# A change to a kernel

A Trainium2 kernel in raw Bass. Each change is traced through the code before it is run; then its result is given, and at the end why.

## The inputs

From the reference program:

~~~python
kernel_name = 'mk_seq_preln_d1_jaxref_r4_ec02d0'
~~~

The reference program's inputs, by name, type and shape:

~~~text
L0_attn_x: float32 [8, 1024, 256]
L0_attn_w_qkv: float32 [768, 256]
L0_attn_w_out: float32 [256, 256]
L0_attn_b_out: float32 [256]
L0_ffn_norm1_w: float32 [256]
L0_ffn_norm2_w: float32 [256]
L0_ffn_Wq: float32 [256, 256]
L0_ffn_Wdkv: float32 [128, 256]
L0_ffn_Wuk: float32 [256, 128]
L0_ffn_Wuv: float32 [256, 128]
L0_ffn_Wo: float32 [256, 256]
L0_ffn_ln_g: float32 [128]
L0_ffn_ln_b: float32 [128]
L0_ffn_gate_w: float32 [4, 256]
L0_ffn_gate_b: float32 [4]
L0_ffn_W1: float32 [4, 1024, 256]
L0_ffn_b1: float32 [4, 1024]
L0_ffn_W2: float32 [4, 256, 1024]
L0_ffn_b2: float32 [4, 256]
~~~

## The kernel

This version passes the check below. Parts that the changes do not touch are left out, as marked.

~~~python
from contextlib import ExitStack
import concourse.bass as bass
from concourse import mybir
P = 128
D = 256
HEADS, HD = 16, 16
LAT = 128
EXPERTS, HID = 4, 1024
B, T = 8, 1024
TT = T // P
DC = D // P
HC = HID // P
HALF = 512
GROUP = 4
GROUPS = HEADS // GROUP
VC = P // GROUP
PARTS = 3
TERMS = [(0, 0), (1, 0), (2, 0), (0, 1), (1, 1), (0, 2)]
STACK = len(TERMS) * HD
SCALE = 1.0 / 4.0
MASKED = -1e30
SLOTS = 3
F32 = mybir.dt.float32
BF16 = mybir.dt.bfloat16
ALU = mybir.AluOpType
ACT = mybir.ActivationFunctionType
AX_X = mybir.AxisListType.X
STEPS = []
# ... lines 29 to 32 left out
NSTEP = len(STEPS)
NALL = GROUPS * NSTEP
# ... lines 35 to 41 left out
        half = STEPS[i][0]
# ... lines 43 to 58 left out
def closes(s):
    i = s % NSTEP
    return i == NSTEP - 1 or STEPS[i + 1][0] != STEPS[i][0]
UNITS = [("q", 0), ("k", 0), ("q", 1), ("k", 1)]
NU = len(UNITS)
SCHED = [attention_schedule(0), attention_schedule(1)]
def plan_slots():
    uses = [("xt", 0, c) for c in range(DC)]
    uses += [("proj", 0, 0), ("proj", 0, 1)]
    for u in range(NU):
        uses.append(("swap", 0, u))
        if u + 2 < NU:
            uses.append(("proj", 0, u + 2))
    uses += [("v", 0, h) for h in range(2)]
    uses += [x for x in SCHED[0] if x[0] in ("num", "den")]
    uses += [("yt", 0, c) for c in range(DC)] + [("op", 0, h) for h in range(2)]
    uses += [("xt", 1, c) for c in range(DC)]
    uses += [("lat",), ("proj", 1, 0), ("proj", 1, 2), ("lt",), ("swap", 1, 0), ("swap", 1, 2)]
    uses += [("proj", 1, 1), ("proj", 1, 3), ("swap", 1, 1), ("swap", 1, 3)]
    uses += [("v", 1, h) for h in range(2)]
    uses += [x for x in SCHED[1] if x[0] in ("num", "max")]
    uses += [("yt", 1, c) for c in range(DC)] + [("op", 1, h) for h in range(2)]
    uses += [("xt", 2, c) for c in range(DC)]
    uses += [("gate",), ("oht",)] + [("b2", h) for h in range(2)]
    for e in range(EXPERTS):
        uses += [("h", e, h, n) for h in range(2) for n in range(HC // 2)]
        uses += [("y", e, h) for h in range(2)]
    return {key: n for n, key in enumerate(uses)}
ORDER = [[0, 1, 2, 3], [0, 2, 1, 3]]
SLOT = plan_slots()
BANK = {x: n for n, x in enumerate(x for a in range(2) for x in SCHED[a] if x[0] in ("ot", "mx"))}
HALVES = {x: n for n, x in enumerate(("pv", a, s) for a in range(2) for s in range(NALL) if closes(s))}
def jobs_before(a, n, rotated):
    return 2 * n + rotated if a == 0 else 2 * NU + n
def build(nc, x, wqkv, wout, bout, norms, wq, wdkv, wuk, wuv, wo, lnp, gate, gate_b, w1, b1, w2, b2,
          cos, sin, perm, ident_f, ident_b, mask_b, out):
    scratch = nc.dram_tensor("head_parts", (6, HEADS, PARTS, HD, T), BF16, kind="Internal").ap()
    max_scratch = nc.dram_tensor("max_parts", (2, PARTS, GROUP, T), BF16, kind="Internal").ap()
    with ExitStack() as ctx:
        def sb(name, shape, dt=F32):
            return ctx.enter_context(nc.sbuf_tensor(name, shape, dt))
        def sem(name):
            return ctx.enter_context(nc.semaphore(name))
        slots = [ctx.enter_context(nc.psum_tensor(f"slot{i}", [P, 2 * HALF], F32)) for i in range(SLOTS)]
        o_bank = ctx.enter_context(nc.psum_tensor("o_bank", [P, HALF], F32))
        t_bank = ctx.enter_context(nc.psum_tensor("t_bank", [P, HALF], F32))
# ... lines 105 to 113 left out
        gate_b_sb = sb("gate_b_sb", [P, EXPERTS])
        norms_sb = sb("norms_sb", [P, 2, DC])
        ln_sb = sb("ln_sb", [P, 2])
        b1_sb = sb("b1_sb", [P, EXPERTS, HC])
        b2_sb = sb("b2_sb", [EXPERTS, D])
        cos_sb = sb("cos_sb", [P, 2, T])
        sin_sb = sb("sin_sb", [P, 2, T])
        perm_sb = sb("perm_sb", [P, 2, P])
        idf = sb("idf", [P, P])
        idb = sb("idb", [P, P], BF16)
        mask_sb = sb("mask_sb", [P, 2, P], BF16)
        xs = sb("xs", [P, TT, D])
        xn = sb("xn", [P, TT, D])
        zs = sb("zs", [P, TT, D])
        xt = sb("xt", [P, DC, T])
        tmp = sb("tmp", [P, 4 * T])
# ... lines 130 to 135 left out
        plain = sb("plain", [P, 2, 2, GROUP * T], BF16)
        turned = sb("turned", [P, 2, 2, GROUP * T], BF16)
        prob = sb("prob", [P, 2, GROUP * HALF])
# ... lines 139 to 149 left out
        top = sb("top", [P, TT])
        onehot = sb("onehot", [P, TT, EXPERTS])
        oht = sb("oht", [EXPERTS, T])
        hidden = [prob[:, :, :].rearrange("p a n -> p (a n)"), tmp[:, :]]
        expert = [plain[:, i].rearrange("p a n -> p (a n)").bitcast(F32) for i in range(2)]
        s_const = sem("s_const")
        values_padded = sem("values_padded")
        ones_written = sem("ones_written")
# ... lines 158 to 163 left out
        normed = sem("normed")
# ... lines 165 to 168 left out
        onehot_ready = sem("onehot_ready")
        parts_out = [sem(f"parts_out{i}") for i in range(2)]
        stack_in = [sem(f"stack_in{i}") for i in range(2)]
        pv_done = sem("pv_done")
# ... lines 173 to 177 left out
        max_out = sem("max_out")
        max_in = [sem(f"max_in{i}") for i in range(2)]
        xr_done = sem("xr_done")
        w_landed = [sem(f"w_landed{i}") for i in range(2)]
        out_done = sem("out_done")
        in_loop = ([x_landed, v_step, var_ready, std_ready, normed, bias_added, cos_done,
                    rot_done, split_done, onehot_ready, pv_done, o_filled, o_drained, t_filled, t_drained,
                    max_split, max_out, xr_done, out_done] + slot_filled + slot_drained
                   + parts_out + stack_in + max_in + w_landed)
        def filled(eng, key):
            n = SLOT[key]
            eng.wait_ge(slot_filled[n % SLOTS], n // SLOTS + 1)
            return slots[n % SLOTS]
        def wait_drained(eng, key):
            n = SLOT[key]
            eng.wait_ge(slot_drained[n % SLOTS], n // SLOTS + 1)
        def drained(key):
            return slot_drained[SLOT[key] % SLOTS]
        consts = [(wqkv_sb, wqkv), (wout_sb, wout), (wq_sb, wq), (wdkv_sb, wdkv), (wuk_sb, wuk), (wuv_sb, wuv),
                  (wo_sb, wo), (gate_sb, gate), (bout_sb, bout), (gate_b_sb, gate_b), (norms_sb, norms),
                  (ln_sb, lnp), (b1_sb, b1), (b2_sb, b2), (cos_sb, cos), (sin_sb, sin), (perm_sb, perm),
                  (idf, ident_f), (idb, ident_b), (mask_sb, mask_b)]
        with nc.Block(no_gpsimd_drain=True) as block:
            @block.sync
            def _(sp):
                for dst, src in consts:
                    sp.dma_start(dst[:], src).then_inc(s_const, 16)
                sp.wait_ge(s_const, 16 * len(consts))
            @block.vector
            def _(dve):
                nc.vector.memset(vs[:], 0.0).then_inc(values_padded, 1)
                dve.wait_ge(values_padded, 1)
                nc.vector.memset(vs[:, :, :, HD:HD + 1], 1.0).then_inc(values_padded, 1)
                dve.wait_ge(values_padded, 2)
            @block.gpsimd
            def _(pool):
                for par in range(2):
                    nc.gpsimd.memset(turned[STACK:STACK + PARTS, par, 1, :], 1.0).then_inc(ones_written, 1)
                pool.wait_ge(ones_written, 2)
        with nc.Fori(0, B, 1) as b:
            with nc.Block(no_gpsimd_drain=True) as block:
                x_b = x[bass.ds(b, 1)].rearrange("b (t p) d -> p (b t) d", p=P)
                out_b = out[bass.ds(b, 1)].rearrange("b (t p) d -> p (b t) d", p=P)
                @block.sync
                def _(sp):
                    sp.dma_start(xs[:], x_b).then_inc(x_landed, 16)
                    def store_parts(a, n, rotated):
                        tensor, blk = UNITS[ORDER[a][n]]
                        job = jobs_before(a, n, rotated)
                        row = 4 * a + 2 * rotated * (1 - a) + (tensor == "k")
                        sp.wait_ge(split_done, job + 1)
                        for t in range(PARTS):
                            sp.dma_start(scratch[row, 8 * blk:8 * blk + 8, t],
                                         parts[:, job % 2, t, :]).then_inc(parts_out[job % 2], 16)
                    def load_stack(dst, row, g, side, par):
                        h0 = GROUP * g
                        at = 0
# ... lines 235 to 240 left out
                    def load_group(a, g):
                        par = g % 2
                        if a == 0:
                            if g >= 2:
                                sp.wait_ge(pv_done, NSTEP * (g - 1))
                            for par_out in range(2):
                                sp.wait_ge(parts_out[par_out], 16 * PARTS * (2 if g < 2 else 4))
                            for side in range(2):
                                load_stack(plain[:, par, side], side, g, side, par)
                                load_stack(turned[:, par, side], 2 + side, g, side, par)
                        else:
                            sp.wait_ge(pv_done, NSTEP * (GROUPS + g - 1))
                            for par_out in range(2):
                                sp.wait_ge(parts_out[par_out], 16 * PARTS * 6)
                            for side in range(2):
                                load_stack(turned[:, par, side], 4 + side, g, side, par)
# ... lines 257 to 263 left out
                        store_parts(0, n, 1)
                    load_group(0, 2)
                    load_group(0, 3)
                    def load_expert(e):
                        sp.dma_start(expert[e % 2][:, 0:DC * HID], w1[e]).then_inc(w_landed[e % 2], 16)
                        sp.dma_start(expert[e % 2][:, DC * HID:], w2[e]).then_inc(w_landed[e % 2], 16)
                    sp.wait_ge(pv_done, NALL)
                    load_expert(0)
                    load_expert(1)
                    for n in range(4):
                        store_parts(1, n, 1)
                    def move_max(g):
                        par = g % 2
                        sp.wait_ge(max_split, g + 1)
                        for t in range(PARTS):
                            sp.dma_start(max_scratch[par, t].rearrange("j (r n) -> (j r) n", n=P),
                                         mpart[:, t, :]).then_inc(max_out, 16)
                        sp.wait_ge(max_out, 16 * PARTS * (g + 1))
                        sp.dma_start(turned[STACK:STACK + PARTS, par, 0, :].rearrange("p (h n) -> p h n", h=GROUP),
                                     max_scratch[par]).then_inc(max_in[par], 16)
                    load_group(1, 0)
                    load_group(1, 1)
# ... lines 286 to 288 left out
                    move_max(2)
                    load_group(1, 3)
                    move_max(3)
                    for e in range(2, EXPERTS):
                        wait_drained(sp, ("y", e - 2, 1))
                        load_expert(e)
                    for h in range(2):
                        wait_drained(sp, ("y", EXPERTS - 1, h))
                    sp.dma_start(out_b, xs[:]).then_inc(out_done, 16)
                    sp.wait_ge(out_done, 16)
                @block.tensor
                def _(pe):
                    def take(key):
                        n = SLOT[key]
                        if n >= SLOTS:
                            pe.wait_ge(slot_drained[n % SLOTS], n // SLOTS)
                        return slots[n % SLOTS]
                    def give(key, ins):
                        ins.then_inc(slot_filled[SLOT[key] % SLOTS], 1)
                    def transposes(key, src):
                        slot = take(key)
                        for t in range(TT):
                            last = nc.tensor.transpose(slot[:, t * P:(t + 1) * P], src(t), idf[:])
                        give(key, last)
# ... lines 313 to 363 left out
                    def head(buf, par, side, j, rows):
                        return buf[0:rows, par, side, j * T:(j + 1) * T]
# ... lines 366 to 505 left out
                    give(("gate",), last)
                    pe.wait_ge(onehot_ready, 1)
                    slot = take(("oht",))
                    for t in range(TT):
                        last = nc.tensor.transpose(slot[0:EXPERTS, t * P:(t + 1) * P], onehot[:, t, :], idf[:])
                    give(("oht",), last)
                    wait_drained(pe, ("oht",))
                    for h in range(2):
                        slot = take(("b2", h))
                        for i in range(4):
                            t = 4 * h + i
                            last = nc.tensor.matmul(slot[:, i * D:(i + 1) * D], oht[:, t * P:(t + 1) * P], b2_sb[:],
                                                    start=True, stop=True)
                        give(("b2", h), last)
                    for e in range(EXPERTS):
                        pe.wait_ge(w_landed[e % 2], 32 * (e // 2 + 1))
                        for h in range(2):
                            cols = slice(h * HALF, (h + 1) * HALF)
                            for n in range(HC // 2):
                                slot = take(("h", e, h, n))
                                for k in range(2):
                                    at = (2 * n + k) * P
                                    for c in range(DC):
                                        last = nc.tensor.matmul(slot[:, k * HALF:(k + 1) * HALF],
                                                                expert[e % 2][:, c * HID + at:c * HID + at + P],
                                                                xt[:, c, cols], start=c == 0, stop=c == DC - 1)
                                give(("h", e, h, n), last)
                        for h in range(2):
                            wait_drained(pe, ("h", e, h, HC // 2 - 1))
                            slot = take(("y", e, h))
                            for i in range(4):
                                for n in range(HC):
                                    at = DC * HID + n * D
                                    last = nc.tensor.matmul(slot[:, i * D:(i + 1) * D],
                                                            hidden[h][:, n * HALF + i * P:n * HALF + (i + 1) * P],
                                                            expert[e % 2][:, at:at + D], start=n == 0, stop=n == HC - 1)
                            give(("y", e, h), last)
                @block.scalar
                def _(act):
                    def roots(n):
                        act.wait_ge(var_ready, n)
                        nc.scalar.activation(t8[:, 1, :], t8[:, 0, :], ACT.Sqrt).then_inc(std_ready, 1)
                    def evacuate_q(a, n):
                        u = ORDER[a][n]
                        if n >= 2:
                            filled(act, ("swap", a, ORDER[a][n - 2]))
                            act.wait_ge(cos_done, NU * a + n - 1)
                            if a == 0:
                                act.wait_ge(split_done, jobs_before(0, n - 2, 0) + 1)
                        slot = filled(act, ("proj", a, u))
                        nc.scalar.activation(qs[n % 2], slot[:], ACT.Copy).then_inc(drained(("proj", a, u)), 1)
                    def evacuate_v(a):
                        for h in range(2):
                            slot = filled(act, ("v", a, h))
                            nc.scalar.activation(vs[:, 4 * h:4 * h + 4, :, 0:HD],
                                                 slot[:].rearrange("p (t h d) -> p t h d", t=4, h=HEADS),
                                                 ACT.Copy).then_inc(drained(("v", a, h)), 1)
# ... lines 563 to 587 left out
                    slot = filled(act, ("yt", 0, 0))
                    nc.scalar.activation(xt[:, 0, :], slot[:], ACT.Copy).then_inc(drained(("yt", 0, 0)), 1)
                    roots(2)
                    roots(3)
                    slot = filled(act, ("xt", 1, 0))
                    nc.scalar.activation(xt[:, 0, :], slot[:], ACT.Copy,
                                         scale=norms_sb[:, 0, 0:1]).then_inc(drained(("xt", 1, 0)), 1)
                    roots(4)
                    for n in range(NU):
# ... lines 597 to 599 left out
                    slot = filled(act, ("yt", 1, 0))
                    nc.scalar.activation(xt[:, 0, :], slot[:], ACT.Copy).then_inc(drained(("yt", 1, 0)), 1)
                    roots(5)
                    slot = filled(act, ("xt", 2, 0))
                    nc.scalar.activation(xt[:, 0, :], slot[:], ACT.Copy,
                                         scale=norms_sb[:, 1, 0:1]).then_inc(drained(("xt", 2, 0)), 1)
                    for e in range(EXPERTS):
                        for h in range(2):
                            if e >= 1:
                                filled(act, ("y", e - 1, h))
                            for n in range(HC // 2):
                                slot = filled(act, ("h", e, h, n))
                                for k in range(2):
                                    at = 2 * n + k
                                    ins = nc.scalar.activation(hidden[h][:, at * HALF:(at + 1) * HALF],
                                                               slot[:, k * HALF:(k + 1) * HALF], ACT.Relu,
                                                               bias=b1_sb[:, e, at:at + 1])
                                ins.then_inc(drained(("h", e, h, n)), 1)
                @block.gpsimd
                def _(pool):
                    pool.wait_ge(normed, 1)
                    nc.gpsimd.tensor_tensor(xs[:], xs[:], bout_sb[:].unsqueeze(1).to_broadcast([P, TT, D]),
                                            ALU.add).then_inc(bias_added, 1)
                    def cosines(a, n):
                        u = ORDER[a][n]
                        wait_drained(pool, ("proj", a, u))
                        if NU * a + n >= 1:
                            pool.wait_ge(rot_done, NU * a + n)
                        nc.gpsimd.tensor_tensor(cosq, qs[n % 2], cos_sb[:, a, :], ALU.mult).then_inc(cos_done, 1)
                    for n in range(NU):
                        cosines(0, n)
                    for n in range(NU):
                        cosines(1, n)
                @block.vector
                def _(dve):
                    steps = [0]
                    def link(ins):
                        steps[0] += 1
                        ins.then_inc(v_step, 1)
                        dve.wait_ge(v_step, steps[0])
                    def token_stats(src):
                        for t in range(TT):
                            ins = nc.vector.bn_stats(stats[:, t, :], src(t))
                        link(ins)
                        for t in range(TT):
                            ins = nc.vector.bn_aggr(mv[:, t, :], stats[:, t, :])
                        link(ins)
                    def inverse_root(n, src, eps, dst):
                        nc.vector.tensor_scalar(t8[:, 0, :], src, eps, None, ALU.add).then_inc(var_ready, 1)
                        dve.wait_ge(std_ready, n)
                        link(nc.vector.reciprocal(dst, t8[:, 1, :]))
# ... lines 651 to 661 left out
                    def plain_parts(n):
                        wait_drained(dve, ("proj", 0, ORDER[0][n]))
                        split(0, n, 0, qs[n % 2])
# ... lines 665 to 714 left out
                    def residual(dst, key, h):
                        slot = filled(dve, key)
                        part = dst[:, 4 * h:4 * h + 4, :].rearrange("p t d -> p (t d)")
                        nc.vector.tensor_tensor(part, slot[:], part, ALU.add).then_inc(drained(key), 1)
                        wait_drained(dve, key)
# ... lines 720 to 727 left out
                    nc.vector.tensor_copy(xt[:, 1, :], slot[:]).then_inc(drained(("xt", 0, 1)), 1)
# ... lines 729 to 783 left out
                    nc.vector.tensor_tensor(logits[:], slot[:, 0:TT * EXPERTS].rearrange("p (t e) -> p t e", e=EXPERTS),
                                            gate_b_sb[:].unsqueeze(1).to_broadcast([P, TT, EXPERTS]),
                                            ALU.add).then_inc(drained(("gate",)), 1)
                    wait_drained(dve, ("gate",))
                    link(nc.vector.reduce_max(top[:], logits[:], AX_X))
                    link(nc.vector.tensor_tensor(onehot[:], logits[:], top[:].unsqueeze(2).to_broadcast([P, TT, EXPERTS]),
                                                 ALU.is_ge))
                    link(nc.vector.tensor_copy(top[:], onehot[:, :, 0]))
                    for e in range(1, EXPERTS):
                        ins = nc.vector.tensor_tensor(onehot[:, :, e], onehot[:, :, e], top[:], ALU.is_gt)
                        if e < EXPERTS - 1:
                            link(ins)
                            link(nc.vector.tensor_tensor(top[:], top[:], onehot[:, :, e], ALU.max))
                    ins.then_inc(onehot_ready, 1)
                    dve.wait_ge(onehot_ready, 1)
                    slot = filled(dve, ("oht",))
                    nc.vector.tensor_copy(oht[:], slot[0:EXPERTS, :]).then_inc(drained(("oht",)), 1)
                    dve.wait_ge(xr_done, 1)
                    for h in range(2):
                        residual(xs, ("b2", h), h)
                    for e in range(EXPERTS):
                        for h in range(2):
                            slot = filled(dve, ("y", e, h))
                            for i in range(4):
                                t = 4 * h + i
                                ins = nc.vector.scalar_tensor_tensor(
                                    out=xs[:, t, :], in0=slot[:, i * D:(i + 1) * D], scalar=onehot[:, t, e:e + 1],
                                    in1=xs[:, t, :], op0=ALU.mult, op1=ALU.add)
                                if i < 3:
                                    continue
                                ins.then_inc(drained(("y", e, h)), 1)
                            wait_drained(dve, ("y", e, h))
            for s in in_loop:
                nc.sync.sem_clear(s)
            nc.all_engine_barrier()
def kernel(L0_attn_x, L0_attn_w_qkv, L0_attn_w_out, L0_attn_b_out, L0_ffn_norm1_w, L0_ffn_norm2_w, L0_ffn_Wq,
# ... lines 820 to 825 left out
    def chunked(w):
        w = np.asarray(w)
        return np.ascontiguousarray(w.T.reshape(-1, P, w.shape[0]).transpose(1, 0, 2))
    def columns(v):
        v = np.asarray(v)
        v = v.reshape(*v.shape[:-1], -1, P)
        return np.ascontiguousarray(np.moveaxis(v, -1, 0))
    def every_partition(v):
        return np.ascontiguousarray(np.broadcast_to(np.asarray(v), (P, np.asarray(v).shape[-1])))
    f32 = np.float32
    half = HD // 2
# ... lines 837 to 846 left out
    cos = np.stack([np.cos(angle0), np.cos(angle1)], 1).astype(f32)
    sin = np.stack([np.sin(angle0) * sign0, np.sin(angle1) * sign1], 1).astype(f32)
    perm = np.zeros((P, 2, P), f32)
# ... lines 850 to 852 left out
    at = np.arange(P)
    keys_first = np.where(at[:, None] > at[None, :], MASKED, 0.0)
    mask = np.stack([keys_first, keys_first.T], 1)
    W1, W2 = np.asarray(L0_ffn_W1), np.asarray(L0_ffn_W2)
    arrays = {
        "x": np.asarray(L0_attn_x),
        "wqkv": chunked(L0_attn_w_qkv), "wout": chunked(L0_attn_w_out), "bout": every_partition(L0_attn_b_out),
# ... lines 860 to 862 left out
        "lnp": np.ascontiguousarray(np.stack([np.asarray(L0_ffn_ln_g), np.asarray(L0_ffn_ln_b)], 1)),
        "gate": chunked(L0_ffn_gate_w), "gate_b": every_partition(L0_ffn_gate_b),
        "w1": np.stack([chunked(W1[e]).reshape(P, -1) for e in range(EXPERTS)]),
        "b1": columns(L0_ffn_b1),
        "w2": np.stack([chunked(W2[e]).reshape(P, -1) for e in range(EXPERTS)]),
        "b2": np.asarray(L0_ffn_b2),
        "cos": cos, "sin": sin, "perm": perm,
        "ident_f": ident, "ident_b": ident.astype(ml_dtypes.bfloat16), "mask_b": mask.astype(ml_dtypes.bfloat16),
    }
    nc = bacc.Bacc("TRN2", target_bir_lowering=False, num_devices=1)
    args = {}
    for name, a in arrays.items():
        arrays[name] = a = np.ascontiguousarray(a)
        args[name] = nc.dram_tensor("in_" + name, a.shape, mybir.dt.from_np(a.dtype), kind="ExternalInput").ap()
    out = nc.dram_tensor("out_x", (B, T, D), F32, kind="ExternalOutput").ap()
# ... lines 878 to 881 left out
~~~

## The check

Each version is built for the chip and then run in the instruction-level simulator with its race detector on. The run must end, and the outputs must be finite and agree with the reference within bounds. A version can fail by a data race, a semaphore race, a deadlock, NaN or inf, wrong values, a read of memory that it has not written, or a refusal by the build. The simulator fills memory that was never written with NaN and refuses most reads of bytes that still belong to an earlier tile. The race detector takes semaphore waits and drains, with what follows from them, as order. Queue order serves between TensorE's matmuls and transposes, except in the row-tile case below; on another engine it does not order a compute instruction's write after an earlier compute instruction's read, whatever the distance. It also counts as data races, when nothing orders them, two engines on one PSUM bank and 32-partition quadrant, reads included; two matmuls from different row tiles of one tiling mode into one bank and quadrant; and two Pool instructions in which different Q7 cores both read or both write the same 16 partitions, the cores being counted from each operand's start partition. A wait on an engine's compute instruction covers its earlier compute instructions. Most reads of SBUF or PSUM bytes last written under another tensor's name are refused, padding included.

## Change 1, to the kernel above

~~~diff
--- before.py
+++ after.py
@@ -20,7 +20,12 @@
 SCALE = 1.0 / 4.0
 MASKED = -1e30
 SLOTS = 3
+UNROLL = 17
+TILES = -(-(B * TT + EXPERTS - 1) // UNROLL) * UNROLL
+GATHERED = 4
 F32 = mybir.dt.float32
+I32 = mybir.dt.int32
+U32 = mybir.dt.uint32
 BF16 = mybir.dt.bfloat16
 ALU = mybir.AluOpType
 ACT = mybir.ActivationFunctionType
@@ -80,9 +85,6 @@
     uses += [("yt", 1, c) for c in range(DC)] + [("op", 1, h) for h in range(2)]
     uses += [("xt", 2, c) for c in range(DC)]
     uses += [("gate",), ("oht",)] + [("b2", h) for h in range(2)]
-    for e in range(EXPERTS):
-        uses += [("h", e, h, n) for h in range(2) for n in range(HC // 2)]
-        uses += [("y", e, h) for h in range(2)]
     return {key: n for n, key in enumerate(uses)}
 ORDER = [[0, 1, 2, 3], [0, 2, 1, 3]]
 SLOT = plan_slots()
@@ -91,7 +93,15 @@
 def jobs_before(a, n, rotated):
     return 2 * n + rotated if a == 0 else 2 * NU + n
 def build(nc, x, wqkv, wout, bout, norms, wq, wdkv, wuk, wuv, wo, lnp, gate, gate_b, w1, b1, w2, b2,
-          cos, sin, perm, ident_f, ident_b, mask_b, out):
+          cos, sin, perm, ident_f, ident_b, mask_b, before, starts, tile_ids, token_ids, no_token, zero_row, out):
+    rows = nc.dram_tensor("rows", (B * T + 1, 2 * D), F32, kind="Internal").ap()
+    chosen = nc.dram_tensor("chosen", (B, P, TT, EXPERTS), F32, kind="Internal").ap()
+    build_sequences(nc, x, wqkv, wout, bout, norms, wq, wdkv, wuk, wuv, wo, lnp, gate, gate_b, b2,
+                    cos, sin, perm, ident_f, ident_b, mask_b, rows, chosen)
+    build_experts(nc, rows, chosen, norms, w1, b1, w2, ident_f, before, starts, tile_ids, token_ids, no_token,
+                  zero_row, out)
+def build_sequences(nc, x, wqkv, wout, bout, norms, wq, wdkv, wuk, wuv, wo, lnp, gate, gate_b, b2,
+                    cos, sin, perm, ident_f, ident_b, mask_b, rows, chosen):
     scratch = nc.dram_tensor("head_parts", (6, HEADS, PARTS, HD, T), BF16, kind="Internal").ap()
     max_scratch = nc.dram_tensor("max_parts", (2, PARTS, GROUP, T), BF16, kind="Internal").ap()
     with ExitStack() as ctx:
@@ -114,7 +124,6 @@
         gate_b_sb = sb("gate_b_sb", [P, EXPERTS])
         norms_sb = sb("norms_sb", [P, 2, DC])
         ln_sb = sb("ln_sb", [P, 2])
-        b1_sb = sb("b1_sb", [P, EXPERTS, HC])
         b2_sb = sb("b2_sb", [EXPERTS, D])
         cos_sb = sb("cos_sb", [P, 2, T])
         sin_sb = sb("sin_sb", [P, 2, T])
@@ -150,8 +159,6 @@
         top = sb("top", [P, TT])
         onehot = sb("onehot", [P, TT, EXPERTS])
         oht = sb("oht", [EXPERTS, T])
-        hidden = [prob[:, :, :].rearrange("p a n -> p (a n)"), tmp[:, :]]
-        expert = [plain[:, i].rearrange("p a n -> p (a n)").bitcast(F32) for i in range(2)]
         s_const = sem("s_const")
         values_padded = sem("values_padded")
         ones_written = sem("ones_written")
@@ -178,12 +185,11 @@
         max_out = sem("max_out")
         max_in = [sem(f"max_in{i}") for i in range(2)]
         xr_done = sem("xr_done")
-        w_landed = [sem(f"w_landed{i}") for i in range(2)]
         out_done = sem("out_done")
         in_loop = ([x_landed, v_step, var_ready, std_ready, normed, bias_added, cos_done,
                     rot_done, split_done, onehot_ready, pv_done, o_filled, o_drained, t_filled, t_drained,
                     max_split, max_out, xr_done, out_done] + slot_filled + slot_drained
-                   + parts_out + stack_in + max_in + w_landed)
+                   + parts_out + stack_in + max_in)
         def filled(eng, key):
             n = SLOT[key]
             eng.wait_ge(slot_filled[n % SLOTS], n // SLOTS + 1)
@@ -195,7 +201,7 @@
             return slot_drained[SLOT[key] % SLOTS]
         consts = [(wqkv_sb, wqkv), (wout_sb, wout), (wq_sb, wq), (wdkv_sb, wdkv), (wuk_sb, wuk), (wuv_sb, wuv),
                   (wo_sb, wo), (gate_sb, gate), (bout_sb, bout), (gate_b_sb, gate_b), (norms_sb, norms),
-                  (ln_sb, lnp), (b1_sb, b1), (b2_sb, b2), (cos_sb, cos), (sin_sb, sin), (perm_sb, perm),
+                  (ln_sb, lnp), (b2_sb, b2), (cos_sb, cos), (sin_sb, sin), (perm_sb, perm),
                   (idf, ident_f), (idb, ident_b), (mask_sb, mask_b)]
         with nc.Block(no_gpsimd_drain=True) as block:
             @block.sync
@@ -217,7 +223,8 @@
         with nc.Fori(0, B, 1) as b:
             with nc.Block(no_gpsimd_drain=True) as block:
                 x_b = x[bass.ds(b, 1)].rearrange("b (t p) d -> p (b t) d", p=P)
-                out_b = out[bass.ds(b, 1)].rearrange("b (t p) d -> p (b t) d", p=P)
+                rows_b = rows[0:B * T].rearrange("(b t p) c -> b p t c", b=B, p=P)[bass.ds(b, 1)].rearrange("b p t c -> (b p) t c")
+                chosen_b = chosen[bass.ds(b, 1)].rearrange("b p t e -> (b p) t e")
                 @block.sync
                 def _(sp):
                     sp.dma_start(xs[:], x_b).then_inc(x_landed, 16)
@@ -264,12 +271,6 @@
                         store_parts(0, n, 1)
                     load_group(0, 2)
                     load_group(0, 3)
-                    def load_expert(e):
-                        sp.dma_start(expert[e % 2][:, 0:DC * HID], w1[e]).then_inc(w_landed[e % 2], 16)
-                        sp.dma_start(expert[e % 2][:, DC * HID:], w2[e]).then_inc(w_landed[e % 2], 16)
-                    sp.wait_ge(pv_done, NALL)
-                    load_expert(0)
-                    load_expert(1)
                     for n in range(4):
                         store_parts(1, n, 1)
                     def move_max(g):
@@ -289,13 +290,14 @@
                     move_max(2)
                     load_group(1, 3)
                     move_max(3)
-                    for e in range(2, EXPERTS):
-                        wait_drained(sp, ("y", e - 2, 1))
-                        load_expert(e)
+                    sp.wait_ge(normed, 3)
+                    sp.dma_start(rows_b[:, :, 0:D], xn[:]).then_inc(out_done, 16)
+                    sp.wait_ge(onehot_ready, 1)
+                    sp.dma_start(chosen_b, onehot[:]).then_inc(out_done, 16)
                     for h in range(2):
-                        wait_drained(sp, ("y", EXPERTS - 1, h))
-                    sp.dma_start(out_b, xs[:]).then_inc(out_done, 16)
-                    sp.wait_ge(out_done, 16)
+                        wait_drained(sp, ("b2", h))
+                    sp.dma_start(rows_b[:, :, D:2 * D], xs[:]).then_inc(out_done, 16)
+                    sp.wait_ge(out_done, 48)
                 @block.tensor
                 def _(pe):
                     def take(key):
@@ -517,29 +519,6 @@
                             last = nc.tensor.matmul(slot[:, i * D:(i + 1) * D], oht[:, t * P:(t + 1) * P], b2_sb[:],
                                                     start=True, stop=True)
                         give(("b2", h), last)
-                    for e in range(EXPERTS):
-                        pe.wait_ge(w_landed[e % 2], 32 * (e // 2 + 1))
-                        for h in range(2):
-                            cols = slice(h * HALF, (h + 1) * HALF)
-                            for n in range(HC // 2):
-                                slot = take(("h", e, h, n))
-                                for k in range(2):
-                                    at = (2 * n + k) * P
-                                    for c in range(DC):
-                                        last = nc.tensor.matmul(slot[:, k * HALF:(k + 1) * HALF],
-                                                                expert[e % 2][:, c * HID + at:c * HID + at + P],
-                                                                xt[:, c, cols], start=c == 0, stop=c == DC - 1)
-                                give(("h", e, h, n), last)
-                        for h in range(2):
-                            wait_drained(pe, ("h", e, h, HC // 2 - 1))
-                            slot = take(("y", e, h))
-                            for i in range(4):
-                                for n in range(HC):
-                                    at = DC * HID + n * D
-                                    last = nc.tensor.matmul(slot[:, i * D:(i + 1) * D],
-                                                            hidden[h][:, n * HALF + i * P:n * HALF + (i + 1) * P],
-                                                            expert[e % 2][:, at:at + D], start=n == 0, stop=n == HC - 1)
-                            give(("y", e, h), last)
                 @block.scalar
                 def _(act):
                     def roots(n):
@@ -603,18 +582,6 @@
                     slot = filled(act, ("xt", 2, 0))
                     nc.scalar.activation(xt[:, 0, :], slot[:], ACT.Copy,
                                          scale=norms_sb[:, 1, 0:1]).then_inc(drained(("xt", 2, 0)), 1)
-                    for e in range(EXPERTS):
-                        for h in range(2):
-                            if e >= 1:
-                                filled(act, ("y", e - 1, h))
-                            for n in range(HC // 2):
-                                slot = filled(act, ("h", e, h, n))
-                                for k in range(2):
-                                    at = 2 * n + k
-                                    ins = nc.scalar.activation(hidden[h][:, at * HALF:(at + 1) * HALF],
-                                                               slot[:, k * HALF:(k + 1) * HALF], ACT.Relu,
-                                                               bias=b1_sb[:, e, at:at + 1])
-                                ins.then_inc(drained(("h", e, h, n)), 1)
                 @block.gpsimd
                 def _(pool):
                     pool.wait_ge(normed, 1)
@@ -801,18 +768,268 @@
                     dve.wait_ge(xr_done, 1)
                     for h in range(2):
                         residual(xs, ("b2", h), h)
-                    for e in range(EXPERTS):
-                        for h in range(2):
-                            slot = filled(dve, ("y", e, h))
-                            for i in range(4):
-                                t = 4 * h + i
-                                ins = nc.vector.scalar_tensor_tensor(
-                                    out=xs[:, t, :], in0=slot[:, i * D:(i + 1) * D], scalar=onehot[:, t, e:e + 1],
-                                    in1=xs[:, t, :], op0=ALU.mult, op1=ALU.add)
-                                if i < 3:
-                                    continue
-                                ins.then_inc(drained(("y", e, h)), 1)
-                            wait_drained(dve, ("y", e, h))
+            for s in in_loop:
+                nc.sync.sem_clear(s)
+            nc.all_engine_barrier()
+def build_experts(nc, rows, chosen, norms, w1, b1, w2, ident_f, before, starts, tile_ids, token_ids, no_token,
+                  zero_row, out):
+    table = nc.dram_tensor("token_of_slot", (P * TILES, 1), U32, kind="Internal").ap()
+    out_rows = out.rearrange("b t d -> (b t) d")
+    NT = B * TT
+    with ExitStack() as ctx:
+        def sb(name, shape, dt=F32):
+            return ctx.enter_context(nc.sbuf_tensor(name, shape, dt))
+        def sem(name):
+            return ctx.enter_context(nc.semaphore(name))
+        def pb(name, shape):
+            return ctx.enter_context(nc.psum_tensor(name, shape, F32))
+        h_ps = pb("h_ps", [P, HID])
+        ht_ps = pb("ht_ps", [P, HC, P])
+        y_ps = [pb(f"y_ps{i}", [P, HALF]) for i in range(2)]
+        x_ps = [pb(f"x_ps{i}", [P, HALF]) for i in range(2)]
+        w1_sb = sb("w1_sb", [P, EXPERTS, DC * HID])
+        w2_sb = sb("w2_sb", [P, EXPERTS, HC * D])
+        b1_sb = sb("b1_sb", [P, EXPERTS, HID])
+        norms_sb = sb("norms2_sb", [P, 2, DC])
+        idf = sb("idf2", [P, P])
+        before_sb = sb("before_sb", [P, 2, P])
+        starts_sb = sb("starts_sb", [P, NT])
+        tile_ids_sb = sb("tile_ids_sb", [P, TILES])
+        token_ids_sb = sb("token_ids_sb", [P, NT], U32)
+        oh = sb("oh", [P, NT, EXPERTS])
+        upto = [sb(f"upto{i}", [P, NT, EXPERTS]) for i in range(2)]
+        slot_of = sb("slot_of", [P, NT, EXPERTS])
+        passed = sb("passed", [P, EXPERTS, NT])
+        tiles = sb("tiles", [P, EXPERTS])
+        ends = sb("ends", [P, EXPERTS])
+        first = sb("first", [P, EXPERTS])
+        slot_f = sb("slot_f", [P, NT])
+        slot_i = sb("slot_i", [P, NT], I32)
+        slot_lo = sb("slot_lo", [P, NT], I32)
+        slot_hi = sb("slot_hi", [P, NT], I32)
+        place = sb("place", [P, NT], U32)
+        tile_expert_f = sb("tile_expert_f", [P, TILES])
+        tile_expert = sb("tile_expert", [P, TILES], I32)
+        tokens = sb("tokens", [P, TILES], U32)
+        now = sb("now", [P, UNROLL], U32)
+        xg = sb("xg", [P, GATHERED, 2 * D])
+        xgt = sb("xgt", [P, 2, DC * P])
+        hs = sb("hs", [P, 2, HID])
+        hst = sb("hst", [P, 2, HC, P])
+        yo = sb("yo", [P, GATHERED, D])
+        s_const = sem("s_const2")
+        w_landed = sem("w_landed")
+        table_cleared = sem("table_cleared")
+        ranked = sem("ranked")
+        d_step = sem("d_step")
+        placed = sem("placed")
+        scattered = sem("scattered")
+        tokens_in = sem("tokens_in")
+        experts_ready = sem("experts_ready")
+        now_ready = sem("now_ready")
+        gathered = [sem(f"gathered{i}") for i in range(GATHERED)]
+        stored = [sem(f"stored{i}") for i in range(GATHERED)]
+        x_turned = sem("x_turned")
+        x_drained = sem("x_drained")
+        h_made = sem("h_made")
+        h_drained = sem("h_drained")
+        h_turned = sem("h_turned")
+        ht_drained = sem("ht_drained")
+        y_made = sem("y_made")
+        y_added = sem("y_added")
+        consts = [(norms_sb, norms), (idf, ident_f), (before_sb, before), (starts_sb, starts),
+                  (tile_ids_sb, tile_ids), (token_ids_sb, token_ids)]
+        with nc.Block() as block:
+            @block.sync
+            def _(sp):
+                for dst, src in consts:
+                    sp.dma_start(dst[:], src).then_inc(s_const, 16)
+                sp.dma_start(oh[:].rearrange("p (b t) e -> p b t e", b=B),
+                             chosen.rearrange("b p t e -> p b t e")).then_inc(s_const, 16)
+                sp.dma_start(table.rearrange("(p t) o -> p (t o)", p=P), no_token).then_inc(table_cleared, 16)
+                sp.dma_start(rows[B * T:B * T + 1], zero_row).then_inc(table_cleared, 16)
+                for e in range(EXPERTS):
+                    sp.dma_start(w1_sb[:, e], w1[e]).then_inc(w_landed, 16)
+                    sp.dma_start(w2_sb[:, e], w2[e]).then_inc(w_landed, 16)
+                sp.dma_start(b1_sb[:], b1).then_inc(w_landed, 16)
+                sp.wait_ge(scattered, 16 * NT)
+                sp.dma_start(tokens[:], table.rearrange("(p t) o -> p (t o)", p=P)).then_inc(tokens_in, 16)
+                sp.wait_ge(tokens_in, 16)
+            @block.tensor
+            def _(pe):
+                pe.wait_ge(s_const, 16 * (len(consts) + 1))
+                oh_flat = oh[:].rearrange("p t e -> p (t e)")
+                nc.tensor.matmul(h_ps[:, 0:NT * EXPERTS], before_sb[:, 0, :], oh_flat, start=True, stop=True)
+                nc.tensor.matmul(h_ps[:, HALF:HALF + NT * EXPERTS], before_sb[:, 1, :], oh_flat,
+                                 start=True, stop=True).then_inc(ranked, 1)
+            @block.vector
+            def _(dve):
+                steps = [0]
+                def link(ins):
+                    steps[0] += 1
+                    ins.then_inc(d_step, 1)
+                    dve.wait_ge(d_step, steps[0])
+                dve.wait_ge(ranked, 1)
+                rank = h_ps[:, 0:NT * EXPERTS].rearrange("p (t e) -> p t e", e=EXPERTS)
+                total = h_ps[:, HALF:HALF + NT * EXPERTS].rearrange("p (t e) -> p t e", e=EXPERTS)
+                a, z = upto
+                link(nc.vector.tensor_copy(a[:], total))
+                n = 1
+                while n < NT:
+                    nc.vector.tensor_copy(z[:, 0:n, :], a[:, 0:n, :])
+                    link(nc.vector.tensor_tensor(z[:, n:, :], a[:, n:, :], a[:, 0:NT - n, :], ALU.add))
+                    a, z = z, a
+                    n *= 2
+                link(nc.vector.tensor_tensor(passed[:], starts_sb[:].unsqueeze(1).to_broadcast([P, EXPERTS, NT]),
+                                             a[:, NT - 1, :].unsqueeze(2).to_broadcast([P, EXPERTS, NT]), ALU.is_lt))
+                link(nc.vector.reduce_sum(tiles[:], passed[:], AX_X))
+                link(nc.vector.tensor_copy(ends[:], tiles[:]))
+                for e in range(1, EXPERTS):
+                    link(nc.vector.tensor_tensor(ends[:, e:e + 1], ends[:, e - 1:e], tiles[:, e:e + 1], ALU.add))
+                link(nc.vector.tensor_tensor(first[:], ends[:], tiles[:], ALU.subtract))
+                link(nc.vector.tensor_scalar(first[:], first[:], float(P), None, ALU.mult))
+                link(nc.vector.tensor_tensor(slot_of[:], total, a[:], ALU.subtract))
+                link(nc.vector.tensor_tensor(slot_of[:], rank, slot_of[:], ALU.subtract))
+                link(nc.vector.tensor_tensor(slot_of[:], slot_of[:], first[:].unsqueeze(1).to_broadcast([P, NT, EXPERTS]),
+                                             ALU.add))
+                link(nc.vector.tensor_tensor(slot_of[:], slot_of[:], oh[:], ALU.mult))
+                link(nc.vector.reduce_sum(slot_f[:], slot_of[:], AX_X))
+                link(nc.vector.tensor_copy(slot_i[:], slot_f[:]))
+                link(nc.vector.tensor_scalar(slot_lo[:], slot_i[:], P - 1, None, ALU.bitwise_and))
+                link(nc.vector.tensor_scalar(slot_hi[:], slot_i[:], P.bit_length() - 1, None, ALU.logical_shift_right))
+                nc.vector.scalar_tensor_tensor(out=place[:], in0=slot_lo[:], scalar=float(TILES), in1=slot_hi[:],
+                                               op0=ALU.mult, op1=ALU.add).then_inc(placed, 1)
+                link(nc.vector.tensor_scalar(tile_expert_f[:], tile_ids_sb[:], ends[:, 0:1], None, ALU.is_ge))
+                for e in range(1, EXPERTS - 1):
+                    link(nc.vector.scalar_tensor_tensor(out=tile_expert_f[:], in0=tile_ids_sb[:], scalar=ends[:, e:e + 1],
+                                                        in1=tile_expert_f[:], op0=ALU.is_ge, op1=ALU.add))
+                nc.vector.tensor_copy(tile_expert[:], tile_expert_f[:]).then_inc(experts_ready, 1)
+                dve.wait_ge(experts_ready, 1)
+            @block.gpsimd
+            def _(pool):
+                pool.wait_ge(placed, 1)
+                pool.wait_ge(table_cleared, 32)
+                for t in range(NT):
+                    pool.indirect_dma_start(table, bass.IndirectOffsetOnAxis(ap=place[:, t:t + 1], axis=0),
+                                            token_ids_sb[:, t:t + 1], None).then_inc(scattered, 16)
+        in_loop = ([now_ready, x_turned, x_drained, h_made, h_drained, h_turned, ht_drained, y_made, y_added]
+                   + gathered + stored)
+        with nc.Fori(0, TILES // UNROLL, 1) as r:
+            with nc.Block() as block:
+                @block.gpsimd
+                def _(pool):
+                    def gather(k):
+                        if k >= GATHERED:
+                            pool.wait_ge(y_added, k - GATHERED + 1)
+                        pool.indirect_dma_start(
+                            xg[:, k % GATHERED, :], None, rows,
+                            bass.IndirectOffsetOnAxis(ap=now[:, k:k + 1], axis=0)).then_inc(gathered[k % GATHERED], 16)
+                    def store(k):
+                        pool.wait_ge(y_added, k + 1)
+                        pool.indirect_dma_start(
+                            out_rows, bass.IndirectOffsetOnAxis(ap=now[:, k:k + 1], axis=0),
+                            yo[:, k % GATHERED, :], None, bounds_check=B * T - 1,
+                            oob_is_err=False).then_inc(stored[k % GATHERED], 16)
+                    nc.gpsimd.tensor_copy(now[:], tokens[:, bass.ds(r * UNROLL, UNROLL)]).then_inc(now_ready, 1)
+                    pool.wait_ge(now_ready, 1)
+                    for k in range(GATHERED):
+                        gather(k)
+                    for k in range(UNROLL):
+                        store(k)
+                        if k + GATHERED < UNROLL:
+                            gather(k + GATHERED)
+                    for i in range(GATHERED):
+                        n = len(range(i, UNROLL, GATHERED))
+                        pool.wait_ge(stored[i], 16 * n)
+                @block.tensor
+                def _(pe):
+                    def turn_x(k):
+                        pe.wait_ge(gathered[k % GATHERED], 16 * (k // GATHERED + 1))
+                        if k >= 2:
+                            pe.wait_ge(x_drained, k - 1)
+                        for c in range(DC):
+                            last = nc.tensor.transpose(x_ps[k % 2][:, c * P:(c + 1) * P],
+                                                       xg[:, k % GATHERED, c * P:(c + 1) * P], idf[:])
+                        last.then_inc(x_turned, 1)
+                    def hidden(k, e):
+                        pe.wait_ge(x_drained, k + 1)
+                        if k >= 1:
+                            pe.wait_ge(h_drained, k)
+                        for half in range(2):
+                            for c in range(DC):
+                                w = w1_sb[:, bass.ds(e, 1), c * HID + half * HALF:c * HID + (half + 1) * HALF]
+                                last = nc.tensor.matmul(h_ps[:, half * HALF:(half + 1) * HALF],
+                                                        xgt[:, k % 2, c * P:(c + 1) * P],
+                                                        w.rearrange("p e n -> p (e n)"), start=c == 0, stop=c == DC - 1)
+                        last.then_inc(h_made, 1)
+                    def turn_h(k):
+                        pe.wait_ge(h_drained, k + 1)
+                        if k >= 1:
+                            pe.wait_ge(ht_drained, k)
+                        for c in range(HC):
+                            last = nc.tensor.transpose(ht_ps[:, c, :], hs[:, k % 2, c * P:(c + 1) * P], idf[:])
+                        last.then_inc(h_turned, 1)
+                    def outputs(k, e):
+                        pe.wait_ge(ht_drained, k + 1)
+                        if k >= 2:
+                            pe.wait_ge(y_added, k - 1)
+                        for c in range(HC):
+                            w = w2_sb[:, bass.ds(e, 1), c * D:(c + 1) * D]
+                            last = nc.tensor.matmul(y_ps[k % 2][:, 0:D], hst[:, k % 2, c, :],
+                                                    w.rearrange("p e n -> p (e n)"), start=c == 0, stop=c == HC - 1)
+                        last.then_inc(y_made, 1)
+                    experts = {}
+                    turn_x(0)
+                    pe.wait_ge(w_landed, 16 * (2 * EXPERTS + 1))
+                    for k in range(UNROLL + 1):
+                        if k < UNROLL:
+                            experts[k] = pe.value_load(tile_expert[0:1, bass.ds(r * UNROLL + k, 1)], min_val=0,
+                                                       max_val=EXPERTS - 1)
+                            if k + 1 < UNROLL:
+                                turn_x(k + 1)
+                            hidden(k, experts[k])
+                        if k >= 1:
+                            outputs(k - 1, experts[k - 1])
+                        if k < UNROLL:
+                            turn_h(k)
+                @block.scalar
+                def _(act):
+                    def move_x(k):
+                        act.wait_ge(x_turned, k + 1)
+                        if k >= 2:
+                            act.wait_ge(h_made, k - 1)
+                        for c in range(DC):
+                            ins = nc.scalar.activation(xgt[:, k % 2, c * P:(c + 1) * P], x_ps[k % 2][:, c * P:(c + 1) * P],
+                                                       ACT.Copy, scale=norms_sb[:, 1, c:c + 1])
+                        ins.then_inc(x_drained, 1)
+                    move_x(0)
+                    for k in range(UNROLL):
+                        if k + 1 < UNROLL:
+                            move_x(k + 1)
+                        act.wait_ge(h_turned, k + 1)
+                        if k >= 2:
+                            act.wait_ge(y_made, k - 1)
+                        nc.scalar.activation(hst[:, k % 2], ht_ps[:], ACT.Relu).then_inc(ht_drained, 1)
+                @block.vector
+                def _(dve):
+                    dve.wait_ge(w_landed, 16 * (2 * EXPERTS + 1))
+                    for k in range(UNROLL + 1):
+                        if k < UNROLL:
+                            e = dve.value_load(tile_expert[0:1, bass.ds(r * UNROLL + k, 1)], min_val=0,
+                                               max_val=EXPERTS - 1)
+                            dve.wait_ge(h_made, k + 1)
+                            if k >= 2:
+                                dve.wait_ge(h_turned, k - 1)
+                            nc.vector.tensor_tensor(hs[:, k % 2, :], h_ps[:],
+                                                    b1_sb[:, bass.ds(e, 1), :].rearrange("p e n -> p (e n)"),
+                                                    ALU.add).then_inc(h_drained, 1)
+                        if k >= 1:
+                            j = k - 1
+                            dve.wait_ge(y_made, j + 1)
+                            if j >= GATHERED:
+                                dve.wait_ge(stored[j % GATHERED], 16 * (j // GATHERED))
+                            nc.vector.tensor_tensor(yo[:, j % GATHERED, :], y_ps[j % 2][:, 0:D],
+                                                    xg[:, j % GATHERED, D:2 * D], ALU.add).then_inc(y_added, 1)
             for s in in_loop:
                 nc.sync.sem_clear(s)
             nc.all_engine_barrier()
@@ -853,6 +1070,9 @@
     at = np.arange(P)
     keys_first = np.where(at[:, None] > at[None, :], MASKED, 0.0)
     mask = np.stack([keys_first, keys_first.T], 1)
+    before = np.stack([at[:, None] < at[None, :], np.ones((P, P), bool)], 1).astype(f32)
+    NT = B * TT
+    token_ids = (at[:, None] + P * np.arange(NT)[None, :]).astype(np.uint32)
     W1, W2 = np.asarray(L0_ffn_W1), np.asarray(L0_ffn_W2)
     arrays = {
         "x": np.asarray(L0_attn_x),
@@ -863,9 +1083,12 @@
         "lnp": np.ascontiguousarray(np.stack([np.asarray(L0_ffn_ln_g), np.asarray(L0_ffn_ln_b)], 1)),
         "gate": chunked(L0_ffn_gate_w), "gate_b": every_partition(L0_ffn_gate_b),
         "w1": np.stack([chunked(W1[e]).reshape(P, -1) for e in range(EXPERTS)]),
-        "b1": columns(L0_ffn_b1),
+        "b1": np.broadcast_to(np.asarray(L0_ffn_b1), (P, EXPERTS, HID)),
         "w2": np.stack([chunked(W2[e]).reshape(P, -1) for e in range(EXPERTS)]),
         "b2": np.asarray(L0_ffn_b2),
+        "before": before, "starts": every_partition(np.arange(NT, dtype=f32) * P),
+        "tile_ids": every_partition(np.arange(TILES, dtype=f32)), "token_ids": token_ids,
+        "no_token": np.full((P, TILES), B * T, np.uint32), "zero_row": np.zeros((1, 2 * D), f32),
         "cos": cos, "sin": sin, "perm": perm,
         "ident_f": ident, "ident_b": ident.astype(ml_dtypes.bfloat16), "mask_b": mask.astype(ml_dtypes.bfloat16),
     }
~~~

### Trace

1. The diff, in order.
- Constants: UNROLL = 17, TILES, GATHERED = 4, I32 and U32.
- `plan_slots`: the "h" and "y" keys leave.
- `build`: splits in two, with DRAM `rows` (8193, 512) and `chosen` between.
- Sequence half: `b1_sb`, `hidden`, `expert` and `w_landed` leave. SP loses `load_expert` and `pv_done >= NALL`, and gains three stores on `out_done`. PE, ACT and DVE lose their expert loops.
- Expert half: new SBUF, eight PSUM banks, semaphores, a ranking block, and a loop of 17 tiles per trip.
- Host: `before`, `starts`, `tile_ids`, `token_ids`, `no_token`, `zero_row`, and `b1` repeated over partitions.

2. Sizes. 8·8 + 3 = 67, rounded up to 68 = 4·17. Each expert rounds up at most once, so at most 67 tiles are used. PSUM: `h_ps` 4 KiB, `ht_ps` 4 KiB, two `y_ps` and two `x_ps` of 2 KiB each: 16 KiB, exactly eight banks. SBUF: weights 64 KiB, bias 16, `xg` 8, `hs` 8, `hst` 8, `yo` 4, `xgt` 2, small arrays under 10. That is about 120 KiB, far from the limit.

3. Does the removed `sp.wait_ge(pv_done, NALL)` protect anything else? The later `load_group(1, 0)` waits 3·NSTEP, which covers groups 0 and 2 of parity 0. `load_group(1, 1)` waits 4·NSTEP = NALL. Both stand before `move_max(2)` and the printed later moves. `store_parts(1, …)` writes scratch rows 4 and 5, while layer 0 loads rows 0 to 3. Nothing printed depended on the lost wait alone.

4. Stores. `xn` goes out after `normed >= 3`, `onehot` after `onehot_ready >= 1`, `xs` after both b2 drains. The printed DVE tail after the gate writes neither `xn` nor `onehot` later. `sp.wait_ge(out_done, 48)` is the sum of all three, so no partial count matters, and the next trip cannot overwrite early. The lines incrementing `normed` are left out; three "xt" uses agree with 3. The removed loops' waits guarded only their own slots and buffers, and b2 is now the last slot use and SP and DVE both wait for its drain.

5. Semaphores of the first half: `s_const`, `values_padded` and `ones_written` are never cleared, and their contexts close before `s_const2` opens. Could a reused semaphore start high? That depends on how the builder hands out semaphores. No printed line decides it and the Trainium skill does not say, so it stays an open risk.

6. Constants of the expert half. PE waits `s_const` 16·7 = 112, the whole of six constants and `oh`. DVE follows through `ranked` and Pool through `placed`, so `starts_sb`, `tile_ids_sb` and `token_ids_sb` have landed. `before[:, 0]` is k < m, so `rank` counts earlier partitions; `total` counts all. The two matmuls write 256 columns each, in different banks.

7. Scan: n = 1, 2, 4, 8, 16, 32. The unlinked copy writes `z[:, 0:n]` and the linked add writes `z[:, n:]`; both read `a`. The wait on the add covers the copy, and the swap follows it. Result: an inclusive prefix. `passed` counts t·128 < count, the ceiling of count/128. `slot_of` = rank − (total − a) + first, and −(total − a) is the exclusive prefix. Each operation has at most one PSUM input, as the Trainium skill's PSUM page requires.

8. Slot to address: low 7 bits times 68 plus slot >> 7. The largest is 127·68 + 67 = 8703, inside 8704 rows. These values are far below 2^24, so fp32 arithmetic is exact. `onehot` selects exactly one expert, as `top` blocks later ties, so the 64 scatters name distinct rows. Pool waits `table_cleared` 32, the sum of both clears, and SP reads back after `scattered` 1024 = 16·64. The DMA page's full-count rule is met.

9. Tile expert: the number of ends at or below the tile id, over ends 0 to 2, gives 0..3. Unused tiles get 3, inside `max_val`. They hold index 8192: the gather reads the zero row, and the scatter skips it because `bounds_check` is 8191.

10. Gathers: k = 4 waits `y_added` 1, k = 16 waits 13, so the earlier user of the `xg` slot has been transposed and added. Two gathers on one semaphore are never in flight together, because the older was consumed first. Stores: DVE j = 4 waits `stored[0]` 16, j = 16 waits 64. The final counts are 80, 64, 64, 64 and match `range(i, 17, 4)`. `now` is rewritten only after these waits and the trip's end.

11. PE reuse: `turn_x(2)` waits `x_drained` 1; `hidden(1)` waits `h_drained` 1 and `x_drained` 2; `turn_h(1)` waits `ht_drained` 1; `outputs(2)` waits `y_added` 1. ACT: `move_x(2)` waits `h_made` 1, freeing `xgt[:, 0]`; `hst` at k = 2 waits `y_made` 1. DVE: `hs` at k = 2 waits `h_turned` 1. Each equals the completion of the bank's or buffer's previous user, and the same waits order same-engine rewrites. At k = 16 the formulas hold unchanged.

12. Is there a cycle? At k = 0, PE turns x0 and x1, makes h0 after ACT's first move, then needs DVE for `turn_h(0)`. DVE needs only h0. At k = 1, `outputs(0)` needs ACT, which has x1 and h0 turned. DVE then adds y0, releasing `gather(4)`, needed only at PE k = 3. The last trip, k = 17, does `outputs(16)` alone, and DVE adds j = 16. No cycle.

13. Values. W1 is [P, 2, 1024] and W2 [P, 8, 256], matching `c * HID` and `c * D`. Bias before the transpose and Relu after it commute. `norms_sb[:, 1, c]` scales the turned rows as the old evacuation did. The added half carries residual and b2, and the old weight was exactly 1. `w_landed` 144 = 16·9 is awaited by both PE and DVE and never cleared.

14. Forecast. No fault follows from the printed lines. The riskiest new access is the gather into a reused `xg` slot, closed by `pool.wait_ge(y_added, k - GATHERED + 1)`. What remains are the uncleared semaphores of step 5 and the builder's handling of integer immediates. A pass is expected.

Verdict before the run: it passes the check (chance of passing: 70 in 100).

### Result

The version failed with a semaphore race.

~~~text
SemaphoreRace: Pool (I-7444) drains, which waits for semaphore $145 gathered1 to reach 128, the software DGE's count for the DMAs it queued on it, but the semaphore is at 64 after being decremented or cleared without a dma_reset: on hardware Pool is still waiting (dma_reset the semaphore before clearing it).
~~~

## Trying a fix

The message says that a Pool drain needs `gathered1` at 128, the software DGE's count of queued DMAs, and finds 64. One trip of 17 tiles gathers into slot 1 at k = 1, 5, 9 and 13: 4·16 = 64. After two trips 128 is queued, but `nc.sync.sem_clear(s)` emptied the semaphore in between, because the change's `in_loop` ends with `+ gathered + stored`. `gathered[0]` has the same slip, 80 against 160, and so has `stored`. The repair must leave every semaphore of an indirect DMA uncleared, and the waits as printed count from zero. Setting `UNROLL` to 68 leaves `TILES` at 68 and gives one trip, so all waits keep their absolute counts. Removing only the drain would leave the DGE's count wrong. `scattered` is never cleared.

~~~diff
--- before.py
+++ after.py
@@ -21,5 +21,5 @@
 MASKED = -1e30
 SLOTS = 3
-UNROLL = 17
+UNROLL = 68
 TILES = -(-(B * TT + EXPERTS - 1) // UNROLL) * UNROLL
 GATHERED = 4
@@ -913,6 +913,5 @@
                     pool.indirect_dma_start(table, bass.IndirectOffsetOnAxis(ap=place[:, t:t + 1], axis=0),
                                             token_ids_sb[:, t:t + 1], None).then_inc(scattered, 16)
-        in_loop = ([now_ready, x_turned, x_drained, h_made, h_drained, h_turned, ht_drained, y_made, y_added]
-                   + gathered + stored)
+        in_loop = [now_ready, x_turned, x_drained, h_made, h_drained, h_turned, ht_drained, y_made, y_added]
         with nc.Fori(0, TILES // UNROLL, 1) as r:
             with nc.Block() as block:
~~~

At the only block end each `gathered` and `stored` semaphore holds 17·16 = 272, equal to what Pool queued on it, and nothing lowers it later. The waits are formulas in k and extend to k = 67. `now` grows to 68 words per partition, and the 8704-entry table keeps its layout. The new risks are the long unrolled body with its 68 expert values on PE and DVE, the single-trip `Fori`, and a fault the drain hid. Chance of passing: 77 in 100.

The patched version passed the check.

The run confirms that the two hunks together cure the fault, without a chip run. No second fault appeared. "The repair must leave every semaphore of an indirect DMA uncleared" is too strong: the message itself offers a `dma_reset` before the clear. The patch gives up the change's loop of four trips of 17 tiles: one trip now holds all 68. Neither hunk was tested alone, and no other printed place needs mending.

## Why change 1 failed

The rule comes from the message: here the Pool drain waits for `gathered1` to reach the count that the software DGE has for the DMAs it queued on it, and a clear without a `dma_reset` does not lower that count. The message adds that on hardware Pool would still be waiting; no chip was run. Before the change every printed DMA was issued from `sp`, and the blocks carried `no_gpsimd_drain=True`.

The trace in hindsight. Step 10 stopped short. It checked "The final counts are 80, 64, 64, 64" for one trip and ended with the trip, without asking whether the clear also resets the software DGE's count. No step visited `for s in in_loop: nc.sync.sem_clear(s)` together with `+ gathered + stored`, although Pool's own DMAs increment these semaphores in a loop that clears them.

The printed code showed the contrast: both blocks of the sequence half say `no_gpsimd_drain=True`, the new ones say only `nc.Block()`. With `UNROLL = 17`, `nc.Fori(0, TILES // UNROLL, 1)` makes four trips, so the second trip's drain expects twice the first trip's count.

Step 5 looked in the opposite direction, at semaphores that are never cleared. The patched version keeps those unchanged and passes, so that risk did not fail the check. Step 12 looked for a cycle among printed waits only and omitted the drain at the block's end. Step 14 inherited both omissions: its "No fault follows from the printed lines" was wrong, and its list of what remained left out the cleared `gathered` and `stored`. The slot arithmetic of step 8 and the counts of step 10 within one trip hold.

To carry over. When DMAs issued from Pool increment a semaphore that is later cleared or decremented, in a loop or not, compare the software DGE's running count with the semaphore at each later Pool drain, and look for a `dma_reset` before the semaphore is lowered.
